# A change to a kernel

A Trainium2 kernel in raw Bass. Each change is traced through the code before it is run; then its result is given, and at the end why.

## The inputs

From the reference program:

~~~python
kernel_name = 'mk_prb_d1_jaxref_r8_47fc06'
~~~

The reference program's inputs, by name, type and shape:

~~~text
L0_attn_hidden_states: float32 [1, 1024, 256]
L0_attn_Wq_down: float32 [64, 256]
L0_attn_bq_down: float32 [64]
L0_attn_Wkv_down: float32 [64, 256]
L0_attn_bkv_down: float32 [64]
L0_attn_Wq_up: float32 [128, 64]
L0_attn_bq_up: float32 [128]
L0_attn_Wk_up: float32 [128, 64]
L0_attn_bk_up: float32 [128]
L0_attn_Wv_up: float32 [256, 64]
L0_attn_bv_up: float32 [256]
L0_attn_Wo: float32 [256, 256]
L0_attn_bo: float32 [256]
L0_ffn_router_w: float32 [8, 256]
L0_ffn_gate_up_proj: float32 [8, 256, 1024]
L0_ffn_down_proj: float32 [8, 512, 256]
L0_ffn_shared_gate_w: float32 [256, 512]
L0_ffn_shared_up_w: float32 [256, 512]
L0_ffn_shared_down_w: float32 [512, 256]
~~~

## The kernel

This version passes the check below. Parts that the changes do not touch are left out, as marked.

~~~python
from contextlib import ExitStack
import numpy as np
import concourse.bass as bass
from concourse import mybir
F32 = mybir.dt.float32
BF16 = mybir.dt.bfloat16
I32 = mybir.dt.int32
ALU = mybir.AluOpType
ACT = mybir.ActivationFunctionType
AX = mybir.AxisListType
P = 128
T, H = 1024, 256
NH, HD, LAT = 16, 16, 64
E, F = 8, 512
EPS = 1e-5
NT = T // P
KH, KF = H // P, F // P
GH = 4
NG = NH // GH
HALF = T // 2
STRIP = P // GH
PARTS_Q = (0, 0, 0, 1, 1, 2)
PARTS_K = (0, 1, 2, 0, 1, 0)
KROWS = len(PARTS_Q) * HD
ROWS = KROWS + 3
TILES = T // P + E - 1
EARLY = 2
GU = 2 * F
WEXP = KH * GU + KF * H
STACK = GH * T
STACKS_AT = (E // 2) * WEXP
ARENA = STACKS_AT + NG * STACK
STACK_LOADS = (12, 6)
V_BANKS = (0, 1, 6, 7)
WARM_UP = 16
MAXIMA_AFTER = ((0, 0, 0, 0),) * 3 + ((1, 1, 1, 2),) * 4 + ((1, 0, 0, 0),)
LEAD = 3
WIDE = 2 * NG * NT - 12
AHEAD = 24
UP = ((1, 0), (0, 0), (1, 1), (0, 1))
def build_kernel(nc, x, lat_w, lat_b, up_w, up_b, v_w, v_b, rope_c, rope_s, router_w, sgu_w, sdn_w,
# ... lines 42 to 44 left out
    with ctx:
        def sb(name, shape, dt=F32):
            return ctx.enter_context(nc.sbuf_tensor(name, shape, dt))
        def sem(name):
            return ctx.enter_context(nc.semaphore(name))
        ps = ctx.enter_context(nc.psum_tensor("ps", [P, 8, 512], F32))
        part_dram = [nc.dram_tensor(f"parts_{s}", [3, 2, P, T], BF16, kind="Internal").ap() for s in "qk"]
        sorted_x = nc.dram_tensor("sorted_x", [TILES * P, H], F32, kind="Internal").ap()
        sorted_y = nc.dram_tensor("sorted_y", [TILES * P, H], F32, kind="Internal").ap()
# ... lines 54 to 62 left out
        ident_bf = sb("ident_bf", [P, P], BF16)
        before_bf = sb("before_bf", [P, P], BF16)
        ones_bf = sb("ones_bf", [P, P], BF16)
        lat_bias = sb("lat_bias", [P, 1])
        up_bias = sb("up_bias", [P, 4])
        stats = sb("stats", [P, NT, 6])
        mv = sb("mv", [P, NT, 2])
        veps = sb("veps", [P, NT])
# ... lines 71 to 79 left out
        negmax_parts = sb("negmax_parts", [P, P], BF16)
        negmax_rows = sb("negmax_rows", [3 * GH * 4, P], BF16)
# ... lines 82 to 86 left out
        def words(at, n):
            return arena[:, at:at + n]
# ... lines 89 to 92 left out
        at = 0
        def temp(n):
            nonlocal at
            at += n
            return words(at - n, n)
        cos_t, sin_t = temp(T), temp(T)
        plain = temp(2 * T).rearrange("p (s t) -> p s t", s=2)
        parts = temp(2 * 3 * T // 2).bitcast(BF16).rearrange("p (s a t) -> p s a t", s=2, a=3)
        lat = temp(T)
        logit_t = temp(T)
        lat_wt = temp(KH * P).rearrange("p (k n) -> p k n", k=KH)
        up_wt = temp(4 * P)
        v_wt = temp(H)
        v_bias = temp(H)
        out_bias = temp(H)
        router_t = temp(KH * E).rearrange("p (k e) -> p k e", k=KH)
        te = "p (t e) -> p t e"
        lg, pick, pick2, onehot = [temp(NT * E).rearrange(te, t=NT) for _ in range(4)]
        top, pickmax, dest = temp(NT), temp(NT), temp(NT)
        onehot_bf = temp(NT * E // 2).bitcast(BF16)
        ranks = temp(2 * NT * E).rearrange("p (a t e) -> p a t e", a=2, t=NT)
# ... lines 114 to 124 left out
        x_t = work[:, 4 * T:6 * T].rearrange("p (k t) -> p k t", k=KH)
# ... lines 126 to 132 left out
        rot_b = [probs_w[:, 2048 + 512 * n:2560 + 512 * n] for n in range(4)]
# ... lines 134 to 140 left out
        ident = cst[:, 0:P]
        before = cst[:, P:2 * P]
        c0 = 2 * P
        weight_of = cst[:, c0:c0 + 64].rearrange("p (t e) -> p t e", t=NT)
        steps_128 = cst[:, c0 + 64:c0 + 128].rearrange("p (e m) -> p e m", e=E)
        earlier = cst[:, c0 + 128:c0 + 192].rearrange("p (e m) -> p e m", e=E)
# ... lines 147 to 149 left out
        consts_in, latw_in, upw_in, rope_in = sem("consts_in"), sem("latw_in"), sem("upw_in"), sem("rope_in")
        vw_in, router_in, sgu_in, tail_in = sem("vw_in"), sem("router_in"), sem("sgu_in"), sem("tail_in")
        stats_ready, mv_ready, veps_ready = sem("stats_ready"), sem("mv_ready"), sem("veps_ready")
        rstd_ready, half_set = sem("rstd_ready"), sem("half_set")
        xn_ready, xt_psum, xt_ready_a, xt_ready_v = sem("xn_ready"), sem("xt_psum"), sem("xt_ready_a"), sem("xt_ready_v")
        casts_ready, ones_ready = sem("casts_ready"), sem("ones_ready")
        lat_psum, lat_ready = sem("lat_psum"), sem("lat_ready")
        up_psum, plain_ready, swap_psum, swap_read = sem("up_psum"), sem("plain_ready"), sem("swap_psum"), sem("swap_read")
        rot_a_ready, rot_ready = sem("rot_a_ready"), sem("rot_ready")
        high_ready, res1_ready, mid_ready = sem("high_ready"), sem("res1_ready"), sem("mid_ready")
        res2_ready, low_ready = sem("res2_ready"), sem("low_ready")
        parts_stored = [sem(f"parts_stored_{i}") for i in range(8)]
        stacks_in = [[sem(f"stacks_in{g}_{c}") for c in range(2)] for g in range(NG)]
        v_psum, v_ready = sem("v_psum"), sem("v_ready")
        lgt_psum, lgt_ready, lg_psum, lg_ready = sem("lgt_psum"), sem("lgt_ready"), sem("lg_psum"), sem("lg_ready")
        route_step, onehot_ready, rank_psum, ranks_ready = sem("route_step"), sem("onehot_ready"), sem("rank_psum"), sem("ranks_ready")
        top_ready, esc_ready, score_ready, dest_ready = sem("top_ready"), sem("esc_ready"), sem("score_ready"), sem("dest_ready")
        scaled_ready, zero_set, zeros_in, scattered = sem("scaled_ready"), sem("zero_set"), sem("zeros_in"), sem("scattered")
        bias_added = sem("bias_added")
        gu_psum, gu_read, up_copied, hid_ready = sem("gu_psum"), sem("gu_read"), sem("up_copied"), sem("hid_ready")
        max_scores, max_read = sem("max_scores"), sem("max_read")
        split_step, negmax_split, negmax_turned = sem("split_step"), sem("negmax_split"), sem("negmax_turned")
        negmax_copied, negmax_in = sem("negmax_copied"), sem("negmax_in")
# ... lines 173 to 186 left out
        def part_rows(s, a, b, g, c0, c1):
            rows = slice((g % 2) * GH * HD, (g % 2 + 1) * GH * HD)
            return part_dram[s][a:b, g // 2, rows, c0:c1].rearrange("a (h d) t -> a d h t", d=HD)
        def turn_bank(i):
            return 5 if isinstance(i, int) and i == 0 else 2
# ... lines 192 to 204 left out
            def store_parts(n, half_):
                s, c = UP[n % 4]
                sp.wait_ge(low_ready, n + 1)
                sp.dma_start(part_dram[s][:, half_, :, c * HALF:(c + 1) * HALF].rearrange("a p t -> p a t"),
                             parts[:, s, :, c * HALF:(c + 1) * HALF]).then_inc(parts_stored[n], 16)
            def load_stacks(g):
                for row, n_parts in ((0, 3), (3, 2), (5, 1)):
                    for a in range(n_parts):
                        sp.dma_start(k_stack[HD * (row + a):HD * (row + a + 1), g, :, :],
                                     part_rows(1, a, a + 1, g, 0, T).rearrange("a d h t -> (a d) h t")).then_inc(stacks_in[g][0], 16)
                load_q(g, 0)
            def load_q(g, c):
                for row, a in enumerate(PARTS_Q):
                    sp.dma_start(q_stack[HD * row:HD * row + HD, g, c, :, :],
                                 part_rows(0, a, a + 1, g, c * HALF, (c + 1) * HALF).rearrange("a d h t -> (a d) h t"))\
                        .then_inc(stacks_in[g][c], 16)
            def negmax_load(m, g, c):
                sp.wait_ge(negmax_copied, m + 1)
                for a in range(3):
                    sp.dma_start(q_stack[KROWS + a:KROWS + a + 1, g, c, :, :].rearrange("p h t -> p (h t)"),
                                 negmax_rows[16 * a:16 * a + 16, :]).then_inc(negmax_in, 16)
            def load_expert(e, loaded):
                sp.dma_start(exp_w[:, e, 0:KH * GU], gate_up[e].rearrange("(p k) n -> p (k n)", k=KH)).then_inc(loaded, 16)
                sp.dma_start(exp_w[:, e, KH * GU:], down[e].rearrange("(p k) n -> p (k n)", k=KF)).then_inc(loaded, 16)
# ... lines 229 to 277 left out
        def _(act):
# ... lines 279 to 294 left out
            def piece(n, a, src):
                s, c = UP[n % 4]
                return nc.scalar.copy(parts[:, s, a, c * HALF:(c + 1) * HALF], src)
            def middle(n):
                act.wait_ge(res1_ready, n + 1)
                piece(n, 1, res1[n % 2]).then_inc(mid_ready, 1)
            def low(n):
                act.wait_ge(res2_ready, n + 1)
                act.wait_ge(mid_ready, n + 1)
                act.wait_ge(high_ready, n + 1)
                piece(n, 2, res2[n % 2]).then_inc(low_ready, 1)
            for n in range(6):
                if n < 4:
                    s, c = UP[n]
                    act.wait_ge(up_psum, n + 1)
                    nc.scalar.activation(plain[:, s, c * HALF:(c + 1) * HALF], ps[:, (6 + n) % 8, :], ACT.Identity,
                                         bias=up_bias[:, 2 * s:2 * s + 1]).then_inc(plain_ready, 1)
                    act.wait_ge(plain_ready, n + 1)
                    piece(n, 0, plain[:, s, c * HALF:(c + 1) * HALF]).then_inc(high_ready, 1)
                if 1 <= n < 5:
                    middle(n - 1)
                if n >= 2:
                    low(n - 2)
            for c in range(2):
                act.wait_ge(lgt_psum, c + 1)
                nc.scalar.copy(logit_t[0:E, c * HALF:(c + 1) * HALF], ps[0:E, 2 + c, :]).then_inc(lgt_ready, 1)
            def shared_unit(u):
                b = 0 if u % 2 == 0 else 6
                act.wait_ge(gu_psum, u + 1)
                if u >= 2:
                    act.wait_ge(hid_ready, u - 1)
                nc.scalar.activation(sh_gate[u % 2], ps[:, b, :], ACT.Silu).then_inc(gu_read, 1)
                nc.scalar.copy(sh_up[u % 2], ps[:, b + 1, :]).then_inc(gu_read, 1)
            act.wait_ge(zeros_in, 16)
            for n in range(4):
                if n == 3:
                    act.wait_ge(negmax_turned, 1)
                    nc.scalar.copy(negmax_rows[:, :], ps[0:48, 6, 0:64].bitcast(BF16)).then_inc(negmax_copied, 1)
                shared_unit(2 * n)
                act.wait_ge(rot_ready, n + 1)
                act.wait_ge(parts_stored[n], 16)
                s, c = UP[n]
                piece(4 + n, 0, plain[:, s, c * HALF:(c + 1) * HALF]).then_inc(high_ready, 1)
                if n == 3:
                    for i in range(2):
                        nc.scalar.copy(token_act[:, i:i + 1], lat_bias[:, :]).then_inc(probs_ready, 1)
                shared_unit(2 * n + 1)
                if n < 3:
                    middle(4 + n)
                    low(4 + n)
            def negmax_copy(m, c):
                act.wait_ge(negmax_turned, m + 1)
                act.wait_ge(negmax_in, 48 * m)
                nc.scalar.copy(negmax_rows[:, :], ps[0:48, 6 + c, 0:64].bitcast(BF16)).then_inc(negmax_copied, 1)
            def exps(g, c, kt):
                step = NT * (2 * g + c) + kt
                for j in range(GH):
                    act.wait_ge(scores_psum, GH * step + j + 1)
                    if j == 0:
                        act.wait_ge(probs_used, step + 1)
                    bank = j if isinstance(step, int) and step >= WIDE else j % 2
                    nc.scalar.activation(probs[:, kt % 2, j, :], ps[:, bank, :], ACT.Exp,
                                         scale=HD ** -0.5).then_inc(probs_ready, 1)
            def acc_copy(g, c, w):
                m = 2 * g + c
                act.wait_ge(probs_used, 2 + NT * (m + 1))
                act.wait_ge(scattered, 16 * NT)
                act.wait_ge(num_ready, 2 * (g // 2) + c + 1)
                act.wait_ge(den_ready, 2 * (g // 2) + c + 1)
                nc.scalar.activation(acc_sb[:, bass.ds(g % 2, 1), c, w, :].rearrange("p o t -> p (o t)"), ps[:, 6 + c, :],
                                     ACT.Copy, scale=rows_of[:, bass.ds(g % 2 + w, 1)]).then_inc(acc_read, 1)
            def half(g, c, last=False):
                for kt in range(LEAD, NT):
                    exps(g, c, kt)
                    if kt == 5 and not last:
                        negmax_copy(2 * g + c + 1, 1 - c)
                if last:
                    return
                for kt in range(LEAD):
                    exps(g + c, 1 - c, kt)
                    if kt < 2 and not (isinstance(g, int) and g == NG - 1):
                        acc_copy(g, c, kt)
# ... lines 377 to 392 left out
            def evacuate(i):
                act.wait_ge(tile_gu_psum, i + 1)
                nc.scalar.activation(tile_gate, ps[:, 0, :], ACT.Silu).then_inc(tile_gate_ready, 1)
            def down_out(i):
                act.wait_ge(tile_y_psum, i + 1)
                if not isinstance(i, int) or i > 0:
                    act.wait_ge(tile_out, 16 * i)
                nc.scalar.copy(tile_y, ps[:, 5, 0:H]).then_inc(tile_y_ready, 1)
                act.wait_ge(tile_y_ready, i + 1)
                act.dma_start(sorted_y[bass.ds(i * P, P), :], tile_y).then_inc(tile_out, 16)
            def ht_copy(i):
                act.wait_ge(tile_ht_psum, i + 1)
                nc.scalar.copy(tile_ht, ps[:, 3, :].rearrange("p (k t) -> p k t", k=KF)).then_inc(tile_ht_ready, 1)
# ... lines 406 to 416 left out
        def _(dve):
# ... lines 418 to 429 left out
            for hf in range(2):
                dve.wait_ge(rstd_ready, hf + 1)
                for t in range(4 * hf, 4 * hf + 4):
                    nc.vector.tensor_scalar(xn[:, t, :], resid[:, t, :], mv[:, t, 0:1], rstd[:, t:t + 1],
                                            ALU.subtract, ALU.mult).then_inc(xn_ready, 1)
            for hf in range(2):
                dve.wait_ge(xt_psum, 2 * hf + 2)
                nc.vector.tensor_copy(x_t[:, 1, hf * HALF:(hf + 1) * HALF], ps[:, 2 * hf + 1, :]).then_inc(xt_ready_v, 1)
            nc.vector.tensor_copy(ident_bf[:, :], ident).then_inc(casts_ready, 1)
            nc.vector.tensor_copy(before_bf[:, :], before).then_inc(casts_ready, 1)
            dve.wait_ge(rope_in, 32)
            for n in range(5):
                if n < 4:
                    s, c = UP[n]
                    tt = slice(c * HALF, (c + 1) * HALF)
                    dve.wait_ge(high_ready, n + 1)
                    if n >= 2:
                        dve.wait_ge(mid_ready, n - 1)
                        dve.wait_ge(res2_ready, n - 1)
                    nc.vector.tensor_tensor(res1[n % 2], plain[:, s, tt], parts[:, s, 0, tt], ALU.subtract).then_inc(res1_ready, 1)
                    dve.wait_ge(swap_psum, n + 1)
                    nc.vector.scalar_tensor_tensor(rot_b[n], ps[:, 2 + n, :], up_bias[:, 2 * s + 1:2 * s + 2], sin_t[:, tt],
                                                   ALU.add, ALU.mult).then_inc(swap_read, 1)
                if n >= 1:
                    s, c = UP[n - 1]
                    dve.wait_ge(mid_ready, n)
                    if n >= 3:
                        dve.wait_ge(low_ready, n - 2)
                    nc.vector.tensor_tensor(res2[(n - 1) % 2], res1[(n - 1) % 2],
                                            parts[:, s, 1, c * HALF:(c + 1) * HALF], ALU.subtract).then_inc(res2_ready, 1)
            dve.wait_ge(vw_in, 48)
            dve.wait_ge(ones_ready, 2)
            for t in range(NT):
                dve.wait_ge(v_psum, 2 * (t // 2) + 2)
                for r in range(2):
                    groups = "p (g r j d) -> p g r j d"
                    nc.vector.tensor_tensor(v_ones[:, r::2, t, :, r * HD:(r + 1) * HD],
                                            ps[:, V_BANKS[t // 2], (t % 2) * H:(t % 2) * H + H].rearrange(groups, r=2, j=GH, d=HD)[:, :, r],
                                            v_bias.rearrange(groups, r=2, j=GH, d=HD)[:, :, r], ALU.add).then_inc(v_ready, 1)
            steps = 0
            def route(ins):
                nonlocal steps
                steps += 1
                ins.then_inc(route_step, 1)
                dve.wait_ge(route_step, steps)
            dve.wait_ge(lg_psum, NT)
            route(nc.vector.tensor_copy(lg, ps[:, 4, 0:NT * E].rearrange("p (t e) -> p t e", t=NT)))
            nc.vector.tensor_reduce(top, lg, AX.X, ALU.max).then_inc(top_ready, 1)
            dve.wait_ge(top_ready, 1)
            route(nc.vector.tensor_tensor(pick, lg, top.unsqueeze(2).to_broadcast([P, NT, E]), ALU.is_equal))
            route(nc.vector.tensor_tensor(pick2, pick, weight_of, ALU.mult))
            route(nc.vector.tensor_reduce(pickmax, pick2, AX.X, ALU.max))
            route(nc.vector.tensor_tensor(onehot, pick2, pickmax.unsqueeze(2).to_broadcast([P, NT, E]), ALU.is_equal))
            nc.vector.tensor_copy(onehot_bf, onehot.rearrange("p t e -> p (t e)")).then_inc(onehot_ready, 1)
            dve.wait_ge(rank_psum, 1)
            nc.vector.tensor_copy(ranks.rearrange("p a t e -> p (a t e)"), ps[:, 5, 0:2 * NT * E]).then_inc(ranks_ready, 1)
            route(nc.vector.memset(passed[:, 0, :], 0.0))
            dve.wait_ge(ranks_ready, 1)
            for t in range(NT):
                route(nc.vector.tensor_tensor(passed[:, t + 1, :], passed[:, t, :], ranks[:, 1, t, :], ALU.add))
            route(nc.vector.tensor_tensor(cmp3, passed[:, NT, :].unsqueeze(2).to_broadcast([P, E, E]), steps_128, ALU.is_gt))
# ... lines 491 to 503 left out
            def row_max(n, c, i):
                dve.wait_ge(max_scores, n + 1)
                nc.vector.tensor_reduce(negmax[:, c, i:i + 1], ps[:, 2 + 2 * (i % 2):4 + 2 * (i % 2), :], AX.XY,
                                        ALU.max, negate=True).then_inc(max_read, 1)
# ... lines 508 to 528 left out
            def invert(k):
                dve.wait_ge(den_ready, 2 + k + 1)
                nc.vector.reciprocal(den[:, k, :], den[:, k, :]).then_inc(inverted, 1)
                dve.wait_ge(inverted, k + 1)
                if k >= 1:
                    dve.wait_ge(attn_ready, k)
                nc.vector.memset(wait_slot[:, :], 0.0)
                nc.vector.stream_shuffle(rden[:, :], den[:, k, :], [(i + HD) % STRIP for i in range(STRIP)]).then_inc(rden_ready, 1)
            def maxima(m, c, tiles):
                for i in tiles:
                    row_max(16 * m + i, c, i)
            def half(m, c, cut=False):
                maxima(m + 1, 1 - c, range(8, 16))
                if cut:
                    negmax_cut(m + 1, 1 - c)
                else:
                    dve.wait_ge(negmax_split, m + 1)
                maxima(m + 2, c, range(8))
# ... lines 547 to 552 left out
            def acc_copy(m):
                c = m % 2
                dve.wait_ge(probs_used, 2 + NT * (m + 1))
                dve.wait_ge(num_ready, 2 + c + 1)
                dve.wait_ge(den_ready, 2 + c + 1)
                for w in range(2):
                    nc.vector.tensor_scalar(acc_sb[:, 1, c, w, :], ps[:, 6 + c, :], rows_of[:, 1 + w:2 + w], None, ALU.mult)\
                        .then_inc(acc_read, 1)
# ... lines 561 to 564 left out
            def token_sum(t, done=token_summed):
                dve.wait_ge(token_psum, t + 1)
                nc.vector.tensor_tensor(resid[:, t, :], ps[:, 4 if t == 1 else 6 + t % 2, 0:H], resid[:, t, :], ALU.add).then_inc(done, 1)
            token_sum(0)
            def xt_copy(i):
                dve.wait_ge(tile_turned, i + 1)
                nc.vector.tensor_copy(tile_xt, ps[:, turn_bank(i), 0:H].rearrange("p (k t) -> p k t", k=KH)).then_inc(tile_xt_ready, 1)
            def gate_up_product(i):
                dve.wait_ge(tile_gate_ready, i + 1)
                nc.vector.tensor_tensor(tile_h, ps[:, 1, :], tile_gate, ALU.mult).then_inc(tile_h_ready, 1)
            def routed(i):
                dve.wait_ge(tile_gu_psum, i + 1)
                xt_copy(i + 1)
                gate_up_product(i)
# ... lines 579 to 586 left out
            def add_routed(t, done):
                dve.wait_ge(gathered_in[t], 16)
                nc.vector.tensor_tensor(resid[:, t, :], resid[:, t, :], gathered[:, t, :], ALU.add).then_inc(done, 1)
# ... lines 590 to 599 left out
        def _(pool):
# ... lines 601 to 610 left out
            pool.dma_start(sorted_x.rearrange("(i p) d -> p i d", p=P),
                           probs_w[:, 0:H].unsqueeze(1).to_broadcast([P, TILES, H])).then_inc(zeros_in, 16)
            pool.wait_ge(vw_in, 48)
            pool.wait_ge(rope_in, 32)
            for t in range(NT):
                pool.wait_ge(xn_ready, t + 1)
                nc.gpsimd.tensor_tensor(resid[:, t, :], resid[:, t, :], out_bias, ALU.add).then_inc(bias_added, 1)
            def shared_unit(u):
                fc, c = u % 4, u // 4
                pool.wait_ge(gu_read, 2 * u + 2)
                nc.gpsimd.tensor_tensor(hid[:, fc, c * HALF:(c + 1) * HALF], sh_gate[u % 2], sh_up[u % 2], ALU.mult)\
                    .then_inc(hid_ready, 1)
            for n in range(4):
                s, c = UP[n]
                tt = slice(c * HALF, (c + 1) * HALF)
                pool.wait_ge(high_ready, n + 1)
                pool.wait_ge(res1_ready, n + 1)
                nc.gpsimd.tensor_tensor(plain[:, s, tt], plain[:, s, tt], cos_t[:, tt], ALU.mult).then_inc(rot_a_ready, 1)
                pool.wait_ge(rot_a_ready, n + 1)
                pool.wait_ge(swap_read, n + 1)
                nc.gpsimd.tensor_tensor(plain[:, s, tt], plain[:, s, tt], rot_b[n], ALU.add).then_inc(rot_ready, 1)
            for n in range(4):
                s, c = UP[n]
                tt = slice(c * HALF, (c + 1) * HALF)
                shared_unit(2 * n)
                pool.wait_ge(high_ready, 5 + n)
                pool.wait_ge(mid_ready, 3 + n)
                pool.wait_ge(res2_ready, 3 + n)
                nc.gpsimd.tensor_tensor(res1[n % 2], plain[:, s, tt], parts[:, s, 0, tt], ALU.subtract).then_inc(res1_ready, 1)
                shared_unit(2 * n + 1)
                pool.wait_ge(mid_ready, 5 + n)
                pool.wait_ge(low_ready, 3 + n)
                nc.gpsimd.tensor_tensor(res2[n % 2], res1[n % 2], parts[:, s, 1, tt], ALU.subtract).then_inc(res2_ready, 1)
            pool.wait_ge(score_ready, 1)
            pool.wait_ge(xt_psum, 4)
            for t in range(NT):
                nc.gpsimd.tensor_scalar(xn[:, t, :], xn[:, t, :], score[:, t:t + 1], None, ALU.mult).then_inc(scaled_ready, 1)
            pool.wait_ge(zeros_in, 16)
            nc.gpsimd.memset(token_pool[:, 0:1], 0.0).then_inc(num_ready, 2)
            nc.gpsimd.memset(token_pool[:, 1:2], 0.0).then_inc(den_ready, 2)
            pool.wait_ge(dest_ready, 1)
            pool.wait_ge(scaled_ready, NT)
# ... lines 653 to 655 left out
            def merge(k):
                r, c = k // 2, k % 2
                pool.wait_ge(acc_read, 2 * (2 + 4 * r + 2 + c + 1))
                nc.gpsimd.tensor_tensor(den[:, k, :], acc_sb[:, 0, c, 1, :], acc_sb[:, 1, c, 1, :], ALU.add).then_inc(den_ready, 1)
                nc.gpsimd.tensor_tensor(attn[:, r, c * HALF:(c + 1) * HALF], acc_sb[:, 0, c, 0, :], acc_sb[:, 1, c, 0, :],
                                        ALU.add).then_inc(num_ready, 1)
            def quotient(k):
                rows = attn[:, k // 2, k % 2 * HALF:(k % 2 + 1) * HALF]
                pool.wait_ge(num_ready, 2 + k + 1)
                pool.wait_ge(rden_ready, k + 1)
                nc.gpsimd.tensor_tensor(rows, rows, rden[:, :], ALU.mult).then_inc(attn_ready, 1)
# ... lines 667 to 694 left out
        def _(pe):
# ... lines 696 to 699 left out
            for hf in range(2):
                pe.wait_ge(xn_ready, 4 * hf + 4)
                for k in range(KH):
                    for t in range(4):
                        last = pe.transpose(ps[:, 2 * hf + k, t * P:(t + 1) * P], xn[:, 4 * hf + t, k::KH], ident)
                    last.then_inc(xt_psum, 1)
            pe.wait_ge(latw_in, 32)
            for c in range(2):
                pe.wait_ge(xt_ready_a, c + 1)
                pe.wait_ge(xt_ready_v, c + 1)
                for k in range(KH):
                    last = pe.matmul(ps[:, 4 + c, :], lat_wt[:, k, :], x_t[:, k, c * HALF:(c + 1) * HALF],
                                     start=(k == 0), stop=(k == KH - 1))
                last.then_inc(lat_psum, 1)
            pe.wait_ge(upw_in, 48)
            for n in range(4):
                s, c = UP[n]
                pe.wait_ge(lat_ready, c + 1)
                for w in range(2):
                    bank = 2 + n if w else (6 + n) % 8
                    pe.matmul(ps[:, bank, :], up_wt[:, (2 * s + w) * P:(2 * s + w + 1) * P], lat[:, c * HALF:(c + 1) * HALF],
                              start=True, stop=True).then_inc(swap_psum if w else up_psum, 1)
            pe.wait_ge(router_in, 16)
            pe.wait_ge(swap_read, 2)
            for c in range(2):
                for k in range(KH):
                    last = pe.matmul(ps[0:E, 2 + c, :], router_t[:, k, :], x_t[:, k, c * HALF:(c + 1) * HALF],
                                     start=(k == 0), stop=(k == KH - 1))
                last.then_inc(lgt_psum, 1)
            pe.wait_ge(vw_in, 48)
            pe.wait_ge(plain_ready, 4)
            for t in range(NT):
                pe.matmul(ps[:, V_BANKS[t // 2], (t % 2) * H:(t % 2) * H + H], lat[:, t * P:(t + 1) * P], v_wt,
                          start=True, stop=True).then_inc(v_psum, 1)
            pe.wait_ge(lgt_ready, 2)
            pe.wait_ge(swap_read, 3)
            for t in range(NT):
                pe.transpose(ps[:, 4, t * E:(t + 1) * E], logit_t[0:E, t * P:(t + 1) * P], ident[0:E, 0:E]).then_inc(lg_psum, 1)
            def rank():
                pe.wait_ge(onehot_ready, 1)
                pe.wait_ge(casts_ready, 3)
                pe.wait_ge(ones_ready, 2)
                pe.wait_ge(swap_read, 4)
                pe.matmul(ps[:, 5, 0:NT * E], before_bf[:, :], onehot_bf, start=True, stop=True)
                pe.matmul(ps[:, 5, NT * E:2 * NT * E], ones_bf[:, :], onehot_bf, start=True, stop=True).then_inc(rank_psum, 1)
            def max_tile(n):
                c, g, j, qt = n // 16 % 2, n // 32, n % 16 // 4, n % 4
                if n % 16 == 0:
                    pe.wait_ge(stacks_in[g][c], 16 * STACK_LOADS[c])
                if n >= 2:
                    pe.wait_ge(max_read, n - 1)
                for kh in range(2):
                    last = pe.matmul(ps[:, 2 + 2 * (n % 2) + kh, :],
                                     q_stack[0:KROWS, g, c, j, qt * P:(qt + 1) * P],
                                     k_stack[0:KROWS, g, j, kh * HALF:(kh + 1) * HALF], start=True, stop=True)
                last.then_inc(max_scores, 1)
            def negmax_turn(m, c):
                pe.wait_ge(negmax_split, m + 1)
                pe.transpose(ps[:, 6 + c, 0:64].bitcast(BF16), negmax_parts[:, :], ident_bf[:, :]).then_inc(negmax_turned, 1)
            fc_units = [(u % 4, u // 4) for u in range(8)]
            maxima = iter(range(AHEAD))
            pe.wait_ge(sgu_in, 16)
            for u, (fc, c) in enumerate(fc_units):
                b = 0 if u % 2 == 0 else 6
                if u < 2:
                    pe.wait_ge(v_ready, NT * (u + 1))
                if u == 3:
                    pe.wait_ge(ranks_ready, 1)
                if u >= 2:
                    pe.wait_ge(gu_read, 2 * (u - 1))
                if u == 7:
                    pe.wait_ge(negmax_copied, 1)
                for w in range(2):
                    for k in range(KH):
                        if (u, w, k) == (6, 1, 1):
                            pe.wait_ge(gu_read, 12)
                            negmax_turn(0, 0)
                        last = pe.matmul(ps[:, b + w, :], sgu[:, k, w * F + fc:(w + 1) * F:KF],
                                         x_t[:, k, c * HALF:(c + 1) * HALF], start=(k == 0), stop=(k == KH - 1))
                        if u == 7 and k == 0:
                            last.then_inc(probs_used, 1)
                        if k == KH - 1 and w == 1:
                            last.then_inc(gu_psum, 1)
                        for _ in range(MAXIMA_AFTER[u][2 * w + k]):
                            max_tile(next(maxima))
                if u == 0:
                    rank()
            for n in maxima:
                max_tile(n)
            pe.wait_ge(gu_read, 16)
            def score_tile(g, c, kt, j):
                step = NT * (2 * g + c) + kt
# ... lines 792 to 801 left out
            def weigh(g, c, kt):
                step = NT * (2 * g + c) + kt
                pe.wait_ge(probs_ready, GH * step + GH + 2)
                for j in range(GH):
                    last = pe.matmul(ps[STRIP * j:STRIP * j + STRIP, 6 + c, :], v_ones[:, g, kt, j, :], probs[:, kt % 2, j, :],
                                     start=(kt == 0), stop=(kt == NT - 1))
                last.then_inc(probs_used, 1)
# ... lines 809 to 849 left out
            def turn_tile(i):
                pe.wait_ge(tile_in, 16 * (i + 1))
                for k in range(KH):
                    last = pe.transpose(ps[:, turn_bank(i), k * P:(k + 1) * P], tile_x[:, k::KH], ident)
                last.then_inc(tile_turned, 1)
# ... lines 855 to 862 left out
            def expert_of(i):
                return pe.value_load(tile_exp_i[0:1, bass.ds(i, 1)], min_val=0, max_val=E - 1)
            def weights(e, at_, n):
                return exp_w[:, bass.ds(e, 1), at_:at_ + n].rearrange("p o n -> p (o n)")
            def gate_up_tile(i, e):
                pe.wait_ge(tile_xt_ready, i + 1)
                for w in range(2):
                    for k in range(KH):
                        last = pe.matmul(ps[:, w, :], tile_xt[:, k, :], weights(e, k * GU + w * F, F),
                                         start=(k == 0), stop=(k == KH - 1))
                last.then_inc(tile_gu_psum, 1)
            def turn_h(i):
                pe.wait_ge(tile_h_ready, i + 1)
                for k in range(KF):
                    last = pe.transpose(ps[:, 3, k * P:(k + 1) * P], tile_h[:, k::KF], ident)
                last.then_inc(tile_ht_psum, 1)
            def down_tile(i, e):
                pe.wait_ge(tile_ht_ready, i + 1)
                for k in range(KF):
                    last = pe.matmul(ps[:, 5, 0:H], tile_ht[:, k, :], weights(e, KH * GU + k * H, H),
                                     start=(k == 0), stop=(k == KF - 1))
                last.then_inc(tile_y_psum, 1)
# ... lines 885 to 906 left out
def _constants():
    ident = np.eye(P, dtype=np.float32)
    before = np.triu(np.ones((P, P), np.float32), 1)
    weight_of = np.tile(np.arange(E, 0, -1, dtype=np.float32), NT)
    steps_128 = np.tile(P * np.arange(E, dtype=np.float32), E)
    earlier = np.tril(np.ones((E, E), np.float32), -1).reshape(-1)
    tile_no = np.repeat(np.arange(TILES, dtype=np.float32), E)
    row = np.concatenate([weight_of, steps_128, earlier, tile_no])
    first = (np.arange(P) % STRIP < HD).astype(np.float32)[:, None]
    return np.concatenate([ident, before, np.tile(row, (P, 1)), first, 1 - first, first], 1)
def _rope():
    dim = H // 4
    inv = (np.float32(1) / np.float32(10000.0) ** (np.arange(0, dim, 2, dtype=np.float32) / np.float32(dim))).astype(np.float32)
    freq = np.outer(np.arange(T, dtype=np.float32), inv).astype(np.float32).T
    cos, sin = np.cos(freq).astype(np.float32), np.sin(freq).astype(np.float32)
    return np.concatenate([cos] * 4), np.concatenate([-sin, -sin, sin, sin])
def kernel(**inputs):
    import concourse.bacc as bacc
    from concourse.bass_utils import run_bass_kernel_spmd
    a = {k.split("_", 1)[1]: np.asarray(v) for k, v in inputs.items()}
    swap = np.r_[64:128, 0:64]
    wq, wk = a["attn_Wq_up"].T, a["attn_Wk_up"].T
    bq, bk = a["attn_bq_up"], a["attn_bk_up"]
    wo = a["attn_Wo"].T.reshape(2, 2, GH, HD, H).transpose(2, 1, 3, 0, 4)
    v_w = np.zeros((P, H), np.float32)
    v_w[64:] = a["attn_Wv_up"].T
    zero = np.zeros((LAT, P), np.float32)
    cos, sin = _rope()
    arrays = {
        "x": a["attn_hidden_states"].reshape(T, H),
        "lat_w": np.concatenate([a["attn_Wq_down"].T, a["attn_Wkv_down"].T], 1),
        "lat_b": np.concatenate([a["attn_bq_down"], a["attn_bkv_down"]])[:, None],
        "up_w": np.concatenate([np.concatenate([wq, wq[:, swap], zero, zero], 1), np.concatenate([zero, zero, wk, wk[:, swap]], 1)], 0),
        "up_b": np.stack([bq, bq[swap], bk, bk[swap]], 1),
        "v_w": v_w,
        "v_b": a["attn_bv_up"],
        "rope_c": cos,
        "rope_s": sin,
        "router_w": a["ffn_router_w"].T,
        "sgu_w": np.concatenate([a["ffn_shared_gate_w"], a["ffn_shared_up_w"]], 1),
        "sdn_w": a["ffn_shared_down_w"],
        "out_w": wo.reshape(P, 2, H),
        "out_b": a["attn_bo"],
        "gate_up": a["ffn_gate_up_proj"],
        "down": a["ffn_down_proj"],
        "consts": _constants(),
        "one_rows": np.ones((ROWS - KROWS, NH, T), mybir.dt.np(BF16)),
    }
    nc = bacc.Bacc("TRN2", target_bir_lowering=False, num_devices=1)
    args = []
    for name, value in arrays.items():
        arrays[name] = np.ascontiguousarray(value)
        args.append(nc.dram_tensor(name, arrays[name].shape, mybir.dt.from_np(arrays[name].dtype), kind="ExternalInput").ap())
    out = nc.dram_tensor("out", [T, H], F32, kind="ExternalOutput").ap()
    build_kernel(nc, *args, out)
    result = run_bass_kernel_spmd(nc, [arrays], core_ids=[0])
    return result.results[0]["out"].reshape(1, T, H)
~~~

## The check

Each version is built for the chip and then run in the instruction-level simulator with its race detector on. The run must end, and the outputs must be finite and agree with the reference within bounds. A version can fail by a data race, a semaphore race, a deadlock, NaN or inf, wrong values, a read of memory that it has not written, or a refusal by the build. The simulator fills memory that was never written with NaN and refuses most reads of bytes that still belong to an earlier tile.

## Change 1, to the kernel above

~~~diff
--- before.py
+++ after.py
@@ -31,9 +31,9 @@
 STACKS_AT = (E // 2) * WEXP
 ARENA = STACKS_AT + NG * STACK
 STACK_LOADS = (12, 6)
-V_BANKS = (0, 1, 6, 7)
+V_BANKS = (4, 5, 2, 3)
 WARM_UP = 16
-MAXIMA_AFTER = ((0, 0, 0, 0),) * 3 + ((1, 1, 1, 2),) * 4 + ((1, 0, 0, 0),)
+MAXIMA_AFTER = ((0, 0, 0, 0),) * 4 + ((1, 2, 1, 2),) * 3 + ((1, 1, 1, 0),)
 LEAD = 3
 WIDE = 2 * NG * NT - 12
 AHEAD = 24
@@ -64,7 +64,7 @@
         before_bf = sb("before_bf", [P, P], BF16)
         ones_bf = sb("ones_bf", [P, P], BF16)
         lat_bias = sb("lat_bias", [P, 1])
-        up_bias = sb("up_bias", [P, 4])
+        up_bias = sb("up_bias", [P, 2])
         stats = sb("stats", [P, NT, 6])
         mv = sb("mv", [P, NT, 2])
         veps = sb("veps", [P, NT])
@@ -99,9 +99,8 @@
         plain = temp(2 * T).rearrange("p (s t) -> p s t", s=2)
         parts = temp(2 * 3 * T // 2).bitcast(BF16).rearrange("p (s a t) -> p s a t", s=2, a=3)
         lat = temp(T)
-        logit_t = temp(T)
         lat_wt = temp(KH * P).rearrange("p (k n) -> p k n", k=KH)
-        up_wt = temp(4 * P)
+        up_wt = temp(2 * P)
         v_wt = temp(H)
         v_bias = temp(H)
         out_bias = temp(H)
@@ -154,14 +153,14 @@
         xn_ready, xt_psum, xt_ready_a, xt_ready_v = sem("xn_ready"), sem("xt_psum"), sem("xt_ready_a"), sem("xt_ready_v")
         casts_ready, ones_ready = sem("casts_ready"), sem("ones_ready")
         lat_psum, lat_ready = sem("lat_psum"), sem("lat_ready")
-        up_psum, plain_ready, swap_psum, swap_read = sem("up_psum"), sem("plain_ready"), sem("swap_psum"), sem("swap_read")
+        up_psum, plain_ready, swapped = sem("up_psum"), sem("plain_ready"), sem("swapped")
         rot_a_ready, rot_ready = sem("rot_a_ready"), sem("rot_ready")
         high_ready, res1_ready, mid_ready = sem("high_ready"), sem("res1_ready"), sem("mid_ready")
         res2_ready, low_ready = sem("res2_ready"), sem("low_ready")
         parts_stored = [sem(f"parts_stored_{i}") for i in range(8)]
         stacks_in = [[sem(f"stacks_in{g}_{c}") for c in range(2)] for g in range(NG)]
         v_psum, v_ready = sem("v_psum"), sem("v_ready")
-        lgt_psum, lgt_ready, lg_psum, lg_ready = sem("lgt_psum"), sem("lgt_ready"), sem("lg_psum"), sem("lg_ready")
+        lg_psum, lg_ready = sem("lg_psum"), sem("lg_ready")
         route_step, onehot_ready, rank_psum, ranks_ready = sem("route_step"), sem("onehot_ready"), sem("rank_psum"), sem("ranks_ready")
         top_ready, esc_ready, score_ready, dest_ready = sem("top_ready"), sem("esc_ready"), sem("score_ready"), sem("dest_ready")
         scaled_ready, zero_set, zeros_in, scattered = sem("scaled_ready"), sem("zero_set"), sem("zeros_in"), sem("scattered")
@@ -308,16 +307,13 @@
                     s, c = UP[n]
                     act.wait_ge(up_psum, n + 1)
                     nc.scalar.activation(plain[:, s, c * HALF:(c + 1) * HALF], ps[:, (6 + n) % 8, :], ACT.Identity,
-                                         bias=up_bias[:, 2 * s:2 * s + 1]).then_inc(plain_ready, 1)
+                                         bias=up_bias[:, s:s + 1]).then_inc(plain_ready, 1)
                     act.wait_ge(plain_ready, n + 1)
                     piece(n, 0, plain[:, s, c * HALF:(c + 1) * HALF]).then_inc(high_ready, 1)
                 if 1 <= n < 5:
                     middle(n - 1)
                 if n >= 2:
                     low(n - 2)
-            for c in range(2):
-                act.wait_ge(lgt_psum, c + 1)
-                nc.scalar.copy(logit_t[0:E, c * HALF:(c + 1) * HALF], ps[0:E, 2 + c, :]).then_inc(lgt_ready, 1)
             def shared_unit(u):
                 b = 0 if u % 2 == 0 else 6
                 act.wait_ge(gu_psum, u + 1)
@@ -327,9 +323,6 @@
                 nc.scalar.copy(sh_up[u % 2], ps[:, b + 1, :]).then_inc(gu_read, 1)
             act.wait_ge(zeros_in, 16)
             for n in range(4):
-                if n == 3:
-                    act.wait_ge(negmax_turned, 1)
-                    nc.scalar.copy(negmax_rows[:, :], ps[0:48, 6, 0:64].bitcast(BF16)).then_inc(negmax_copied, 1)
                 shared_unit(2 * n)
                 act.wait_ge(rot_ready, n + 1)
                 act.wait_ge(parts_stored[n], 16)
@@ -338,6 +331,8 @@
                 if n == 3:
                     for i in range(2):
                         nc.scalar.copy(token_act[:, i:i + 1], lat_bias[:, :]).then_inc(probs_ready, 1)
+                    act.wait_ge(negmax_turned, 1)
+                    nc.scalar.copy(negmax_rows[:, :], ps[0:48, 0, 0:64].bitcast(BF16)).then_inc(negmax_copied, 1)
                 shared_unit(2 * n + 1)
                 if n < 3:
                     middle(4 + n)
@@ -437,7 +432,22 @@
                 nc.vector.tensor_copy(x_t[:, 1, hf * HALF:(hf + 1) * HALF], ps[:, 2 * hf + 1, :]).then_inc(xt_ready_v, 1)
             nc.vector.tensor_copy(ident_bf[:, :], ident).then_inc(casts_ready, 1)
             nc.vector.tensor_copy(before_bf[:, :], before).then_inc(casts_ready, 1)
-            dve.wait_ge(rope_in, 32)
+            steps = 0
+            def route(ins):
+                nonlocal steps
+                steps += 1
+                ins.then_inc(route_step, 1)
+                dve.wait_ge(route_step, steps)
+            dve.wait_ge(lg_psum, NT)
+            nc.vector.tensor_copy(lg, ps[:, 2, 0:NT * E].rearrange("p (t e) -> p t e", t=NT)).then_inc(lg_ready, 1)
+            dve.wait_ge(lg_ready, 1)
+            nc.vector.tensor_reduce(top, lg, AX.X, ALU.max).then_inc(top_ready, 1)
+            dve.wait_ge(top_ready, 1)
+            route(nc.vector.tensor_tensor(pick, lg, top.unsqueeze(2).to_broadcast([P, NT, E]), ALU.is_equal))
+            route(nc.vector.tensor_tensor(pick2, pick, weight_of, ALU.mult))
+            route(nc.vector.tensor_reduce(pickmax, pick2, AX.X, ALU.max))
+            route(nc.vector.tensor_tensor(onehot, pick2, pickmax.unsqueeze(2).to_broadcast([P, NT, E]), ALU.is_equal))
+            nc.vector.tensor_copy(onehot_bf, onehot.rearrange("p t e -> p (t e)")).then_inc(onehot_ready, 1)
             for n in range(5):
                 if n < 4:
                     s, c = UP[n]
@@ -447,9 +457,6 @@
                         dve.wait_ge(mid_ready, n - 1)
                         dve.wait_ge(res2_ready, n - 1)
                     nc.vector.tensor_tensor(res1[n % 2], plain[:, s, tt], parts[:, s, 0, tt], ALU.subtract).then_inc(res1_ready, 1)
-                    dve.wait_ge(swap_psum, n + 1)
-                    nc.vector.scalar_tensor_tensor(rot_b[n], ps[:, 2 + n, :], up_bias[:, 2 * s + 1:2 * s + 2], sin_t[:, tt],
-                                                   ALU.add, ALU.mult).then_inc(swap_read, 1)
                 if n >= 1:
                     s, c = UP[n - 1]
                     dve.wait_ge(mid_ready, n)
@@ -457,6 +464,9 @@
                         dve.wait_ge(low_ready, n - 2)
                     nc.vector.tensor_tensor(res2[(n - 1) % 2], res1[(n - 1) % 2],
                                             parts[:, s, 1, c * HALF:(c + 1) * HALF], ALU.subtract).then_inc(res2_ready, 1)
+                if n == 2:
+                    dve.wait_ge(rank_psum, 1)
+                    nc.vector.tensor_copy(ranks.rearrange("p a t e -> p (a t e)"), ps[:, 3, 0:2 * NT * E]).then_inc(ranks_ready, 1)
             dve.wait_ge(vw_in, 48)
             dve.wait_ge(ones_ready, 2)
             for t in range(NT):
@@ -466,25 +476,8 @@
                     nc.vector.tensor_tensor(v_ones[:, r::2, t, :, r * HD:(r + 1) * HD],
                                             ps[:, V_BANKS[t // 2], (t % 2) * H:(t % 2) * H + H].rearrange(groups, r=2, j=GH, d=HD)[:, :, r],
                                             v_bias.rearrange(groups, r=2, j=GH, d=HD)[:, :, r], ALU.add).then_inc(v_ready, 1)
-            steps = 0
-            def route(ins):
-                nonlocal steps
-                steps += 1
-                ins.then_inc(route_step, 1)
-                dve.wait_ge(route_step, steps)
-            dve.wait_ge(lg_psum, NT)
-            route(nc.vector.tensor_copy(lg, ps[:, 4, 0:NT * E].rearrange("p (t e) -> p t e", t=NT)))
-            nc.vector.tensor_reduce(top, lg, AX.X, ALU.max).then_inc(top_ready, 1)
-            dve.wait_ge(top_ready, 1)
-            route(nc.vector.tensor_tensor(pick, lg, top.unsqueeze(2).to_broadcast([P, NT, E]), ALU.is_equal))
-            route(nc.vector.tensor_tensor(pick2, pick, weight_of, ALU.mult))
-            route(nc.vector.tensor_reduce(pickmax, pick2, AX.X, ALU.max))
-            route(nc.vector.tensor_tensor(onehot, pick2, pickmax.unsqueeze(2).to_broadcast([P, NT, E]), ALU.is_equal))
-            nc.vector.tensor_copy(onehot_bf, onehot.rearrange("p t e -> p (t e)")).then_inc(onehot_ready, 1)
-            dve.wait_ge(rank_psum, 1)
-            nc.vector.tensor_copy(ranks.rearrange("p a t e -> p (a t e)"), ps[:, 5, 0:2 * NT * E]).then_inc(ranks_ready, 1)
+            dve.wait_ge(ranks_ready, 1)
             route(nc.vector.memset(passed[:, 0, :], 0.0))
-            dve.wait_ge(ranks_ready, 1)
             for t in range(NT):
                 route(nc.vector.tensor_tensor(passed[:, t + 1, :], passed[:, t, :], ranks[:, 1, t, :], ALU.add))
             route(nc.vector.tensor_tensor(cmp3, passed[:, NT, :].unsqueeze(2).to_broadcast([P, E, E]), steps_128, ALU.is_gt))
@@ -620,15 +613,21 @@
                 pool.wait_ge(gu_read, 2 * u + 2)
                 nc.gpsimd.tensor_tensor(hid[:, fc, c * HALF:(c + 1) * HALF], sh_gate[u % 2], sh_up[u % 2], ALU.mult)\
                     .then_inc(hid_ready, 1)
-            for n in range(4):
+            def rotate(n):
                 s, c = UP[n]
                 tt = slice(c * HALF, (c + 1) * HALF)
+                pool.wait_ge(plain_ready, n + 1)
+                for lo in (0, 64):
+                    nc.gpsimd.tensor_tensor(rot_b[n][lo:lo + 64, :], plain[64 - lo:128 - lo, s, tt], sin_t[64 - lo:128 - lo, tt],
+                                            ALU.mult).then_inc(swapped, 1)
+                pool.wait_ge(swapped, 2 * n + 2)
                 pool.wait_ge(high_ready, n + 1)
                 pool.wait_ge(res1_ready, n + 1)
                 nc.gpsimd.tensor_tensor(plain[:, s, tt], plain[:, s, tt], cos_t[:, tt], ALU.mult).then_inc(rot_a_ready, 1)
                 pool.wait_ge(rot_a_ready, n + 1)
-                pool.wait_ge(swap_read, n + 1)
                 nc.gpsimd.tensor_tensor(plain[:, s, tt], plain[:, s, tt], rot_b[n], ALU.add).then_inc(rot_ready, 1)
+            rotate(0)
+            rotate(1)
             for n in range(4):
                 s, c = UP[n]
                 tt = slice(c * HALF, (c + 1) * HALF)
@@ -641,6 +640,8 @@
                 pool.wait_ge(mid_ready, 5 + n)
                 pool.wait_ge(low_ready, 3 + n)
                 nc.gpsimd.tensor_tensor(res2[n % 2], res1[n % 2], parts[:, s, 1, tt], ALU.subtract).then_inc(res2_ready, 1)
+                if n < 2:
+                    rotate(n + 2)
             pool.wait_ge(score_ready, 1)
             pool.wait_ge(xt_psum, 4)
             for t in range(NT):
@@ -711,37 +712,31 @@
                     last = pe.matmul(ps[:, 4 + c, :], lat_wt[:, k, :], x_t[:, k, c * HALF:(c + 1) * HALF],
                                      start=(k == 0), stop=(k == KH - 1))
                 last.then_inc(lat_psum, 1)
+            pe.wait_ge(router_in, 16)
+            for t in range(NT):
+                for k in range(KH):
+                    last = pe.matmul(ps[:, 2, t * E:(t + 1) * E], x_t[:, k, t * P:(t + 1) * P], router_t[:, k, :],
+                                     start=(k == 0), stop=(k == KH - 1))
+                last.then_inc(lg_psum, 1)
             pe.wait_ge(upw_in, 48)
             for n in range(4):
                 s, c = UP[n]
                 pe.wait_ge(lat_ready, c + 1)
-                for w in range(2):
-                    bank = 2 + n if w else (6 + n) % 8
-                    pe.matmul(ps[:, bank, :], up_wt[:, (2 * s + w) * P:(2 * s + w + 1) * P], lat[:, c * HALF:(c + 1) * HALF],
-                              start=True, stop=True).then_inc(swap_psum if w else up_psum, 1)
-            pe.wait_ge(router_in, 16)
-            pe.wait_ge(swap_read, 2)
-            for c in range(2):
-                for k in range(KH):
-                    last = pe.matmul(ps[0:E, 2 + c, :], router_t[:, k, :], x_t[:, k, c * HALF:(c + 1) * HALF],
-                                     start=(k == 0), stop=(k == KH - 1))
-                last.then_inc(lgt_psum, 1)
-            pe.wait_ge(vw_in, 48)
-            pe.wait_ge(plain_ready, 4)
-            for t in range(NT):
+                pe.matmul(ps[:, (6 + n) % 8, :], up_wt[:, s * P:(s + 1) * P], lat[:, c * HALF:(c + 1) * HALF],
+                          start=True, stop=True).then_inc(up_psum, 1)
+            def v_tile(t):
                 pe.matmul(ps[:, V_BANKS[t // 2], (t % 2) * H:(t % 2) * H + H], lat[:, t * P:(t + 1) * P], v_wt,
                           start=True, stop=True).then_inc(v_psum, 1)
-            pe.wait_ge(lgt_ready, 2)
-            pe.wait_ge(swap_read, 3)
-            for t in range(NT):
-                pe.transpose(ps[:, 4, t * E:(t + 1) * E], logit_t[0:E, t * P:(t + 1) * P], ident[0:E, 0:E]).then_inc(lg_psum, 1)
-            def rank():
-                pe.wait_ge(onehot_ready, 1)
-                pe.wait_ge(casts_ready, 3)
-                pe.wait_ge(ones_ready, 2)
-                pe.wait_ge(swap_read, 4)
-                pe.matmul(ps[:, 5, 0:NT * E], before_bf[:, :], onehot_bf, start=True, stop=True)
-                pe.matmul(ps[:, 5, NT * E:2 * NT * E], ones_bf[:, :], onehot_bf, start=True, stop=True).then_inc(rank_psum, 1)
+            pe.wait_ge(vw_in, 48)
+            for t in range(6):
+                if t == 4:
+                    pe.wait_ge(lg_ready, 1)
+                v_tile(t)
+            pe.wait_ge(onehot_ready, 1)
+            pe.wait_ge(casts_ready, 3)
+            pe.wait_ge(ones_ready, 2)
+            pe.matmul(ps[:, 3, 0:NT * E], before_bf[:, :], onehot_bf, start=True, stop=True)
+            pe.matmul(ps[:, 3, NT * E:2 * NT * E], ones_bf[:, :], onehot_bf, start=True, stop=True).then_inc(rank_psum, 1)
             def max_tile(n):
                 c, g, j, qt = n // 16 % 2, n // 32, n % 16 // 4, n % 4
                 if n % 16 == 0:
@@ -753,27 +748,25 @@
                                      q_stack[0:KROWS, g, c, j, qt * P:(qt + 1) * P],
                                      k_stack[0:KROWS, g, j, kh * HALF:(kh + 1) * HALF], start=True, stop=True)
                 last.then_inc(max_scores, 1)
-            def negmax_turn(m, c):
+            def negmax_turn(m, c, bank=None):
                 pe.wait_ge(negmax_split, m + 1)
-                pe.transpose(ps[:, 6 + c, 0:64].bitcast(BF16), negmax_parts[:, :], ident_bf[:, :]).then_inc(negmax_turned, 1)
+                pe.transpose(ps[:, 6 + c if bank is None else bank, 0:64].bitcast(BF16), negmax_parts[:, :], ident_bf[:, :]).then_inc(negmax_turned, 1)
             fc_units = [(u % 4, u // 4) for u in range(8)]
             maxima = iter(range(AHEAD))
             pe.wait_ge(sgu_in, 16)
             for u, (fc, c) in enumerate(fc_units):
                 b = 0 if u % 2 == 0 else 6
-                if u < 2:
-                    pe.wait_ge(v_ready, NT * (u + 1))
-                if u == 3:
-                    pe.wait_ge(ranks_ready, 1)
+                if u == 0:
+                    pe.wait_ge(plain_ready, 4)
+                if u == 4:
+                    pe.wait_ge(v_ready, 2 * NT)
                 if u >= 2:
                     pe.wait_ge(gu_read, 2 * (u - 1))
-                if u == 7:
-                    pe.wait_ge(negmax_copied, 1)
                 for w in range(2):
                     for k in range(KH):
-                        if (u, w, k) == (6, 1, 1):
-                            pe.wait_ge(gu_read, 12)
-                            negmax_turn(0, 0)
+                        if (u, w, k) == (7, 1, 1):
+                            pe.wait_ge(gu_read, 14)
+                            negmax_turn(0, 0, 0)
                         last = pe.matmul(ps[:, b + w, :], sgu[:, k, w * F + fc:(w + 1) * F:KF],
                                          x_t[:, k, c * HALF:(c + 1) * HALF], start=(k == 0), stop=(k == KH - 1))
                         if u == 7 and k == 0:
@@ -783,7 +776,9 @@
                         for _ in range(MAXIMA_AFTER[u][2 * w + k]):
                             max_tile(next(maxima))
                 if u == 0:
-                    rank()
+                    pe.wait_ge(ranks_ready, 1)
+                    v_tile(6)
+                    v_tile(7)
             for n in maxima:
                 max_tile(n)
             pe.wait_ge(gu_read, 16)
@@ -919,12 +914,11 @@
     inv = (np.float32(1) / np.float32(10000.0) ** (np.arange(0, dim, 2, dtype=np.float32) / np.float32(dim))).astype(np.float32)
     freq = np.outer(np.arange(T, dtype=np.float32), inv).astype(np.float32).T
     cos, sin = np.cos(freq).astype(np.float32), np.sin(freq).astype(np.float32)
-    return np.concatenate([cos] * 4), np.concatenate([-sin, -sin, sin, sin])
+    return np.concatenate([cos] * 4), np.concatenate([sin, sin, -sin, -sin])
 def kernel(**inputs):
     import concourse.bacc as bacc
     from concourse.bass_utils import run_bass_kernel_spmd
     a = {k.split("_", 1)[1]: np.asarray(v) for k, v in inputs.items()}
-    swap = np.r_[64:128, 0:64]
     wq, wk = a["attn_Wq_up"].T, a["attn_Wk_up"].T
     bq, bk = a["attn_bq_up"], a["attn_bk_up"]
     wo = a["attn_Wo"].T.reshape(2, 2, GH, HD, H).transpose(2, 1, 3, 0, 4)
@@ -936,8 +930,8 @@
         "x": a["attn_hidden_states"].reshape(T, H),
         "lat_w": np.concatenate([a["attn_Wq_down"].T, a["attn_Wkv_down"].T], 1),
         "lat_b": np.concatenate([a["attn_bq_down"], a["attn_bkv_down"]])[:, None],
-        "up_w": np.concatenate([np.concatenate([wq, wq[:, swap], zero, zero], 1), np.concatenate([zero, zero, wk, wk[:, swap]], 1)], 0),
-        "up_b": np.stack([bq, bq[swap], bk, bk[swap]], 1),
+        "up_w": np.concatenate([np.concatenate([wq, zero], 1), np.concatenate([zero, wk], 1)], 0),
+        "up_b": np.stack([bq, bk], 1),
         "v_w": v_w,
         "v_b": a["attn_bv_up"],
         "rope_c": cos,
~~~

### Trace

1. Hunks in order.
- `V_BANKS` becomes (4,5,2,3). `MAXIMA_AFTER` starts at u=4.
- `up_bias` becomes [P,2], `logit_t` goes, `up_wt` becomes 2P.
- Removed semaphores: `swap_psum`, `swap_read`, `lgt_psum`, `lgt_ready`.
- ACT: bias column `s`; logit copies removed; the first negmax copy moves after the high piece of n=3 and reads bank 0.
- DVE: the `rope_in` wait goes; routing moves first and reads bank 2, with `lg_ready`; the `rot_b` op goes; the `ranks` copy from bank 3 sits at n==2.
- POOL: `rotate(n)` writes `rot_b[n]` from partition-swapped `plain`. `rotate(0)` and `rotate(1)` run first; `rotate(2)` and `rotate(3)` run at the end of trips 0 and 1.
- PE: router matmuls into bank 2; up matmuls into banks 6,7,0,1; v tiles 0–5; rank into bank 3; `negmax_turn(0,0,0)` at (7,1,1); v tiles 6,7 after u=0.
- Host: sin sign flipped, swapped weights dropped.

2. Values. Old: `rot_b[p] = plain[swap p]*sin_old[p]`, negative for p<64. New, lo=0: out rows 0:64 = `plain[64:128]*sin_new[64:128]`, and sin_new there is −sin. For lo=64 the factor is +sin. The signs match. `MAXIMA_AFTER` sums to 6·3+3=21, as before (5·4+1), and 3 of the 24 tiles run afterwards. Both inputs of the new Pool op start at the same partition; only the output differs. Whether the build accepts that on GpSimd, the Trainium skill does not say, so this stays a possible refusal.

3. `rot_b` lives in `probs_w[:, 2048+512n:...]`. The zero DMA reads `probs_w[:, 0:H]`, columns 0–255, which is disjoint. Pool waits `rope_in` 32 before `rotate`, so `sin_t` is covered. Pool has `plain_ready` n+1 before the read and `swapped` 2n+2 before overwriting `plain`.

4. Bank 2, router. It earlier held the transposes hf=1,k=0 (`2*hf+k`). PE has passed `xt_ready_a` 2 and `xt_ready_v` 2 before the c=1 latent matmul, so banks 0–3 are drained. Each t group runs k=0,1 back to back before the next `start`, so no group is open when bits are cleared. DVE reads after `lg_psum` 8. `v_tile(4)` writes bank 2 after `lg_ready` 1. Closed.

5. Banks 4 and 5, v tiles 0–3. The up loop waits `lat_ready` c+1 with c=0,0,1,1, so both latent banks are read before `v_tile(0)`. DVE waits `v_psum` 2,2,4,4,6,6,8,8, a whole bank each time.

6. Bank 3. Rank is written after `onehot_ready`; DVE copies after `rank_psum`; v tiles 6,7 follow `ranks_ready` 1. DVE's routing needs only `lg_psum`, which PE raises before any such wait. No cycle here.

7. Shared units on PE. u=0 writes banks 0,1 after `plain_ready` 4, which covers banks 6,7,0,1 for u=1 too. Maxima use banks 2–5 from u=4, after `v_ready` 16 (8 tiles × 2). Closed.

8. Pool, ACT, trip by trip. ACT trip n, for n < 3: `shared_unit(2n)`, wait `rot_ready` n+1 and `parts_stored[n]`, high piece, `shared_unit(2n+1)`, `middle(4+n)`, `low(4+n)`.
- Trip 0: ACT su0 needs `gu_psum` 1; Pool su0 needs `gu_read` 2; `rot_ready` 1 is given. Pool res1 needs `high_ready` 5, `mid_ready` 3, `res2_ready` 3. ACT su1, then middle(4) on `res1_ready` 5. Pool su1, res2, `rotate(2)`; ACT low(4) on `res2_ready` 5.
- Trip 1: `rot_ready` 2 given; Pool ends with `rotate(3)`.
- Trip 2 needs `rot_ready` 3, given at the end of Pool trip 0. Trip 3 needs 4, given at the end of trip 1.
No cycle among these.

9. Counts on shared semaphores. `res1_ready` is raised by DVE (1–4) and then Pool (5–8). Pool's first res1 waits `high_ready` 5, `mid_ready` 3, `res2_ready` 3. Could it precede DVE's res1 for n=3? Formerly `rotate` n=3 had waited `res1_ready` 4 on Pool before this. Now `high_ready` 5 comes from ACT trip 0, which follows `low(3)` with `act.wait_ge(res2_ready, 4)` and `middle(3)` with `res1_ready` 4. So all four DVE increments come first. In `rotate(2)`, `res1_ready` 3 and `high_ready` 3 are long met. Closed.

10. `rotate(3)` against `plain`. UP[3]=(0,1) is a region of its own; ACT's piece(7) waits `rot_ready` 4. Pool's res1 of trip 3 waits `high_ready` 8. Closed. `rot_b` reads end at `rot_ready` 4, which ACT waits before any exp into `probs`.

11. The moved negmax turn. PE at (7,1,1) waits `gu_read` 14, met by ACT `shared_unit(6)` at the start of trip 3, so bank 0 is drained. It then waits `negmax_split` 1, which needs 16 row maxima on DVE, hence `max_tile(0..15)`. Before (7,1,1) PE has issued 18+1+1+1=21 tiles. `max_tile(0)` at u=4 waits `stacks_in[0][0]`; `max_tile(16)` waits `stacks_in[0][1]`, loaded from `part_dram`.

12. Which parts does group 0 need? `part_rows` with g=0 reads `part_dram[s][a, g//2=0]`, stored by `store_parts(n, half_)`. `parts` first holds the unrotated pieces n=0..3 and is overwritten by rotated pieces 4..7, so the half index separates the two sets. Group 0 reads half 0. In the passing code maxima began at u=3, before `low(6)` could run (ACT trip 2 follows su4, su5), so group 0 cannot depend on stores 4–7 in full. No new dependency arises.

13. ACT trip 3 order: su6, piece(7), two token copies, wait `negmax_turned` 1, copy, su7 (needs `gu_psum` 8, raised right after the turn). PE's `max_tile(n)` waits `max_read` n−1 from DVE. `max_tile(20)` precedes the turn and needs `max_read` 19, that is row_max 0..18. In the passing code the turn came at (6,1,1) after 15+3=18 tiles, and tiles 18.. came after it. If DVE cuts after row_max 15 and goes on without waiting for the turn, nothing blocks. negmax_cut and the DVE order there are left out.

14. Bank 0 after the turn. The removed `pe.wait_ge(negmax_copied, 1)` guarded reuse. PE later waits `gu_read` 16 before score tiles write banks 0/1. Those increments come from su7's ACT ops, issued after the negmax copy. The Trainium skill's "PSUM — Partial Sum Buffer" page states that ScalarE's queue is strict FIFO and that attached increments fire on completion. The copy only reads bank 0, so su7's completion follows it. Bank conflict at the turn: ACT's reads of banks 0,1 finished at `gu_read` 14.

15. `low(7)` in ACT's left-out lines needs `res2_ready` 8 from Pool trip 3, unchanged. DVE lines 491–503 may use `lg_ready`, which was declared before while no printed line used it. If a left-out line increments it and another waits for 1 (for example for the exp of logit differences), the new increment would meet that wait early. Those lines are left out; the printed ones show only one increment, with waits on DVE and PE.

16. Weighing. No printed line gives a certain race, cycle or wrong value. The riskiest new accesses are the Pool op with shifted output partitions, ordered by `plain_ready` and `swapped`, and the bank 0 reuse, closed by `gu_read` 14 and 16. A refusal, or an unseen use of `lg_ready`, remains possible. The forecast is a pass.

Verdict before the run: it passes the check (chance of passing: 62 in 100).

### Result

The version failed with a data race.

~~~text
RaceCondition: Serialization hazard (Pool instruction with Q7 core 4 reading SBUF partitions 64-79 then Pool instruction with Q7 core 0 reading SBUF partitions 64-79): the earlier instruction is Pool instruction #20 and engine Pool is only synchronized with Pool instructions through #10 when the current instruction issues; two Q7 cores both reading, or both writing, the same 16 SBUF partitions at the same time can corrupt data and hang the Pool engine (seen on trn2 hardware). Make the Pool engine wait for the earlier instruction's completion before it issues the current one.
Earlier instruction:
I-2543 :  PL TensorTensor wait:S[xn_ready]>=8 out=[dt.float32@resid_set+1792:[[2048, 128], [1, 256]]] in=[dt.float32@resid_set+1792:[[2048, 128], [1, 256]], dt.float32@arena_set+9216:[[28672, 128], [1, 256]]] op=AluOpType.add  update:S[bias_added]++1
Current instruction:
I-2545 :  PL TensorTensor wait:S[plain_ready]>=1 out=[dt.float32@probs_set+2048:[[4096, 64], [1, 512]]] in=[dt.float32@arena_set+1838080:[[28672, 64], [1, 512]], dt.float32@arena_set+1836032:[[28672, 64], [1, 512]]] op=AluOpType.mult  update:S[swapped]++1
~~~

## Trying a fix

The earlier instruction is the bias add for `t` = 7 (offset 1792 = 7·256), where core 4 reads partitions 64–79. The current one is `rotate(0)`, `lo` = 0: its inputs start at partition 64 (1838080 = 64·28672 + 3072), so core 0 reads 64–79. Pool has waited only through its instruction #10, not #20. The change's partition-shifted product set this off; `plain_ready` says nothing of Pool's own adds. Each `rotate` must follow completion of the preceding Pool work. The same slip stands before `rotate(1)`, after the full-width `rot_ready` add, and before `rotate(2)` and `rotate(3)`, after the `res2` subtract. The caller sites know those counts: `bias_added` 8, `rot_ready` 1, `res2_ready` 5 and 6. Within `rotate`, both halves use matching core-to-partition pairs, and `swapped` already guards the full-width step.

~~~diff
--- before.py
+++ after.py
@@ -627,5 +627,7 @@
                 pool.wait_ge(rot_a_ready, n + 1)
                 nc.gpsimd.tensor_tensor(plain[:, s, tt], plain[:, s, tt], rot_b[n], ALU.add).then_inc(rot_ready, 1)
+            pool.wait_ge(bias_added, NT)
             rotate(0)
+            pool.wait_ge(rot_ready, 1)
             rotate(1)
             for n in range(4):
@@ -642,4 +644,5 @@
                 nc.gpsimd.tensor_tensor(res2[n % 2], res1[n % 2], parts[:, s, 1, tt], ALU.subtract).then_inc(res2_ready, 1)
                 if n < 2:
+                    pool.wait_ge(res2_ready, 5 + n)
                     rotate(n + 2)
             pool.wait_ge(score_ready, 1)
~~~

Each shifted product now issues after the last earlier full-width Pool instruction has completed. The counts are reachable: eight bias adds, the first rotation, and four DVE increments of `res2_ready` followed by Pool's fifth and sixth. Every awaited Pool increment is already issued, so no cycle is added. The remaining risk is a second fault in the moved banks, the negmax turn or left-out lines, which the first message hid. A pass is more likely than not. Chance of passing: 77 in 100.

The patched version passed the check.

The run confirms that the build takes the shifted Pool products and that the check accepts them behind the added waits. The patched version was not run on a chip. It cures the fault and keeps the products on Pool; it gives up the overlap of Q7 cores at four points, before each `rotate` call. The waits before `rotate(1)`, `rotate(2)` and `rotate(3)` rest on the same rule, but no run tested any of them alone.

## Why change 1 failed

The deciding rule comes from the message: two Q7 cores must not both read, or both write, the same 16 partitions at once, and it reports corruption and hangs on trn2. The Trainium skill's "GPSIMD Engine Reference" supplies the overlap: a core starts the next Pool instruction while other cores may still be busy with the previous one. Before the change, the printed Pool products ran over all 128 partitions in inputs and output alike, so each core kept to its own 16.

The trace in hindsight. Step 3 closed the new Pool product with "Pool has `plain_ready` n+1 before the read and `swapped` 2n+2 before overwriting `plain`". It checked only waits on the same bytes. Step 2 saw that "only the output differs" but treated the shift solely as a possible refusal; the build accepted it. Step 8 lists the `res2` instruction before `rotate(2)`, but only to look for cycles; no step asked whether the Pool instruction before a `rotate` had completed. Step 16 named the product riskiest and closed it with the same two waits, so its "No printed line gives a certain race, cycle or wrong value" is false.

Step 15's `lg_ready` doubt is no fault: the patch leaves `lg_ready` alone, and the patched version passed. The counts of steps 2 and 11 hold.

To carry over. When a change adds or moves a GpSimd compute instruction, count the Q7 cores from the start partition of each operand, and do the same for the Pool instructions before and after it, even on other tensors. Where two instructions let different cores read, or different cores write, the same 16 SBUF partitions, Pool must wait for the earlier one's completion before it issues the later one.
